# A change to a kernel

A Trainium2 kernel in raw Bass. Each change is traced through the code before it is run; then its result is given, and at the end why.

## The inputs

The reference program's inputs, by name, type and shape:

~~~text
x: float32 [2, 2048, 512]
ctx_1024: float32 [2, 77, 512]
mask_SxS_ik1: int32 [2048, 2048]
mask_BxS2_ik0: int32 [2, 77]
L0_xattn_q_w: float32 [512, 512]
L0_xattn_q_b: float32 [512]
L0_xattn_k_w: float32 [512, 512]
L0_xattn_k_b: float32 [512]
L0_xattn_v_w: float32 [512, 512]
L0_xattn_v_b: float32 [512]
L0_xattn_o_w: float32 [512, 512]
L0_xattn_o_b: float32 [512]
L0_xattn_cq_w: float32 [512, 512]
L0_xattn_cq_b: float32 [512]
L0_xattn_ck_w: float32 [512, 512]
L0_xattn_ck_b: float32 [512]
L0_xattn_cv_w: float32 [512, 512]
L0_xattn_cv_b: float32 [512]
L0_xattn_co_w: float32 [512, 512]
L0_xattn_co_b: float32 [512]
L0_xattn_lin1_w: float32 [512, 2048]
L0_xattn_lin1_b: float32 [2048]
L0_xattn_lin2_w: float32 [2048, 512]
L0_xattn_lin2_b: float32 [512]
L0_xattn_ln1_g: float32 [512]
L0_xattn_ln1_b: float32 [512]
L0_xattn_ln2_g: float32 [512]
L0_xattn_ln2_b: float32 [512]
L0_xattn_ln3_g: float32 [512]
L0_xattn_ln3_b: float32 [512]
L1_xattn_Wq: float32 [512, 1024]
L1_xattn_bq: float32 [1024]
L1_xattn_Wk: float32 [512, 1024]
L1_xattn_bk: float32 [1024]
L1_xattn_Wv: float32 [512, 1024]
L1_xattn_bv: float32 [1024]
L1_xattn_Wo: float32 [1024, 512]
L1_xattn_bo: float32 [512]
L1_xattn_gamma: float32 [512]
L1_xattn_beta: float32 [512]
~~~

## The kernel

This version passes the check below. Parts that the changes do not touch are left out, as marked.

~~~python
from contextlib import ExitStack
import concourse.bass as bass
from concourse import mybir
F32 = mybir.dt.float32
F32R = mybir.dt.float32r
BF16 = mybir.dt.bfloat16
I32 = mybir.dt.int32
ALU = mybir.AluOpType
ACT = mybir.ActivationFunctionType
AX = mybir.AxisListType
P = 128
B, S, D = 2, 2048, 512
TOK = B * S
# ... lines 14 to 16 left out
CTX = 77
# ... lines 18 to 20 left out
BANK = 512
KEYS = 512
class Count:
    def __init__(self, sem, step=1, ahead=0):
        self.sem, self.step, self.ahead, self.start = sem, step, ahead, step * ahead
    def done(self, n):
        return n * self.step + self.step * (self.ahead + 1)
# ... lines 28 to 32 left out
        self.psum, self.ready, self.read, self.names = psum, ready, read, names
        self.at = {name: n for n, name in enumerate(names)}
        self.per_bank = [len(range(b, len(names), 8)) for b in range(8)]
        assert len(self.at) == len(names) >= 8
    def bank(self, name):
        return self.psum[:, self.at[name] % 8, :]
    def read_of(self, name):
        return self.read[self.at[name] % 8]
    def free(self, rnd, name):
        n = self.at[name]
        return rnd * self.per_bank[n % 8] + (n // 8 + 1)
    def drained(self, rnd, name):
        n = self.at[name]
        return rnd * self.per_bank[n % 8] + (n // 8 + 2)
    def made(self, rnd, name):
        return rnd * len(self.names) + (len(self.names) + self.at[name] + 1)
    def made_before(self, rnd, name):
        return rnd * len(self.names) + (self.at[name] + 1)
def product(pe, out, w, x, first, last):
    pe.matmul(out, w[1], x[0], start=first, stop=False)
    pe.matmul(out, w[0], x[1], start=False, stop=False)
    return pe.matmul(out, w[0], x[0], start=False, stop=last)
class Stage:
# ... lines 56 to 65 left out
    def sb(self, name, shape, dt=F32):
        return self.ctx.enter_context(self.nc.sbuf_tensor(f"{self.name}_{name}", shape, dt))
    def halves(self, name, shape):
        return [self.sb(f"{name}_{h}", shape, F32R) for h in ("hi", "lo")]
# ... lines 70 to 72 left out
    def count(self, name, step=1, ahead=0):
        return Count(self.sem(name), step, ahead)
    def banks(self, psum, names):
        return Banks(psum, self.sem("ready"), [self.sem(f"read{b}") for b in range(8)], names)
# ... lines 77 to 83 left out
        st = Stage(nc, ctx, name)
# ... lines 85 to 105 left out
def make_constants(nc, ctx):
    st = Stage(nc, ctx, "const")
    ident, half, ones = st.sb("ident", [P, P]), st.sb("minus_half", [P, 1]), st.sb("ones", [P, P])
    made = st.sem("made")
# ... lines 110 to 120 left out
class Tail:
    def __init__(self, st, tiles, residual, out, bias, gain, shift, minus_half):
        assert tiles % 2 == 0
        self.tiles, self.residual, self.out, self.half = tiles, residual, out, minus_half
        self.rows_dram = (bias, gain, shift)
        self.rows = [st.sb(f"row_{n}", [P, D]) for n in ("bias", "gain", "shift")]
        self.res = [st.sb(f"residual{s}", [P, D]) for s in range(2)]
# ... lines 128 to 134 left out
        self.passed = st.sem("waits_passed")
# ... lines 136 to 150 left out
    def load(self, sp, rnd, t):
        n, k, s = self.tile(rnd, t)
        sp.wait_ge(self.var_done.sem, self.var_done.room(n, 2))
        sp.dma_start(self.res[s][:, :], self.residual[bass.ds(n * P, P), :]).then_inc(self.res_in[s].sem, 16)
    def start_dve(self, dve):
        dve.sem_inc(self.var_done.sem, self.var_done.start)
    def store(self, sp, rnd, t):
# ... lines 158 to 169 stand in the diff
            sp.sem_inc(c.sem, c.start)
        self.load_rows(sp)
# ... lines 172 to 182 stand in the diff
        pool.sem_inc(self.gained.sem, self.gained.start)
        pool.wait_ge(self.rows_in.sem, self.rows_in.done(2))
    def pool_bias(self, pool, rnd, t):
# ... lines 186 to 198 stand in the diff
        dve.bn_aggr(self.mean_var[s][:, :], self.stats[s][:, :]).then_inc(self.var_done.sem, 1)
    def pool_rstd(self, pool, rnd, t):
        n, k, s = self.tile(rnd, t)
        pool.wait_ge(self.var_done.sem, self.var_done.done(n))
        pool.sem_inc(self.passed, 1)
        pool.tensor_scalar(self.var_eps[s][:, :], self.mean_var[s][:, 1:2], EPS, None, ALU.add).then_inc(self.eps_added.sem, 1)
        pool.wait_ge(self.eps_added.sem, self.eps_added.done(n))
        pool.tensor_tensor(self.rstd[s][:, :], self.var_eps[s][:, :], self.half[:, :], ALU.pow).then_inc(self.rstd_done.sem, 1)
    def dve_norm(self, dve, rnd, t):
        n, k, s = self.tile(rnd, t)
        dve.wait_ge(self.rstd_done.sem, self.rstd_done.done(n))
        dve.tensor_scalar(self.sum[s][:, :], self.sum[s][:, :], self.mean_var[s][:, 0:1], self.rstd[s][:, :],
                          ALU.subtract, ALU.mult).then_inc(self.normed.sem, 1)
    def pool_finish(self, pool, rnd, t):
        n, k, s = self.tile(rnd, t)
        pool.wait_ge(self.normed.sem, self.normed.done(n))
        pool.wait_ge(self.stored[s].sem, self.stored[s].room(k, 1))
        pool.tensor_tensor(self.y[s][:, :], self.sum[s][:, :], self.rows[1][:, :], ALU.mult).then_inc(self.gained.sem, 1)
        pool.wait_ge(self.gained.sem, self.gained.done(n))
        pool.tensor_tensor(self.y[s][:, :], self.y[s][:, :], self.rows[2][:, :], ALU.add).then_inc(self.finished.sem, 1)
def project(nc, psum, ident, x, mask, weights, biases, halves, v_dram, bias_dram, open_max):
    T = 4
    CH = T * P
    BR = S // CH
    ROUNDS = B * BR
    MT = S // P // ROUNDS
    with ExitStack() as ctx:
        st = Stage(nc, ctx, "project")
# ... lines 227 to 233 left out
        xt = st.halves("xt", [P, KC, CH])
# ... lines 235 to 238 left out
        banks = st.banks(psum, [f"xt{c}" for c in range(KC)] + [f"{n}{o}" for n in "qk" for o in range(KC)]
                         + [f"v{t}" for t in range(T)])
        biases_in = st.count("biases_in", 16)
        ones_set = st.count("ones_set")
        x_in = st.count("x_in", 16)
        mask_in = [st.count(f"mask_in{j}", 16) for j in range(MT)]
        xt_hi = st.count("xt_hi")
# ... lines 246 to 251 left out
        def rounds(eng, one):
            with eng.Fori(0, ROUNDS) as r:
                one(r)
        with nc.Block() as block:
            @block.sync
            def _(sp):
# ... lines 258 to 260 left out
                def load(r):
# ... lines 262 to 292 left out
            def _(pe):
# ... lines 294 to 296 left out
                def one(r):
# ... lines 298 to 324 left out
                def one(r):
                    for c in range(KC):
                        act.wait_ge(banks.ready, banks.made(r, f"xt{c}"))
                        act.wait_ge(banks.ready, banks.made_before(r, f"v{T - 1}"))
                        act.activation(xt[0][:, c, :], banks.bank(f"xt{c}"), ACT.Copy).then_inc(xt_hi.sem, 1)
                    for m, n in enumerate("qk"):
                        act.wait_ge(halves_out[m].sem, halves_out[m].room(r, 1))
                        for o in range(KC):
                            act.wait_ge(banks.ready, banks.made(r, f"{n}{o}"))
                            act.activation(out[m][0][:, o, :], banks.bank(f"{n}{o}"), ACT.Identity,
                                                     bias=bcol[m][:, o:o + 1]).then_inc(out_hi.sem, 1)
# ... lines 336 to 373 left out
def choose_window(nc, psum, ones, open_max, choice):
    NB, NT = S // KEYS, S // P
    with ExitStack() as ctx:
        st = Stage(nc, ctx, "choose")
        is_open = st.sb("is_open", [P, NT * NB])
        rows = st.sb("rows", [P, NB])
        full, empty, which = st.sb("full", [P, NB]), st.sb("empty", [P, NB]), st.sb("which", [P, NB])
        votes, res = st.sb("votes", [P, NB]), st.sb("res", [P, 2])
        place = st.sb("place", [P, NB])
        yes = st.sb("yes", [P, 2])
        step, counted = st.sem("step"), st.sem("counted")
# ... lines 385 to 413 left out
def attend(nc, psum, ident, halves, v_dram, bias_dram, att_dram, sums_dram, blocks, first):
    NK = blocks * KEYS
    G = 4
    NT = S // P
    TG = G // blocks
    HU = 2 if blocks == 1 else 1
    KT = KEYS // P
    U = G * HU
    SETS = 2 if blocks == 1 else 1
    NS = HU * NT * blocks
    N = SETS * NS
    WS, HEADS = NS // U, SETS * HU
    ROUNDS = B * H0 // HEADS
    HV = HD0 + 1
    PLACES = 16 if blocks == 1 else 8
    QW = TG * P
    MV = 2 * HD0
# ... lines 431 to 433 left out
    TOFS, OOFS = 4, 6
    with ExitStack() as ctx:
        st = Stage(nc, ctx, f"attend{blocks}")
        bias = st.sb("bias", [P, NT, NK], BF16)
# ... lines 438 to 441 left out
        pt = [[st.sb(f"weights_t{s}{u}", [P, G, KEYS]) for u in range(HU)] for s in range(2)]
        mx = st.sb("max", [P, 4, G])
# ... lines 444 to 446 left out
        ao = [st.sb(f"out{m}", [HU * MV, S]) for m in range(SETS)]
        fixed_in = st.count("bias_v_in", 16)
        passed = st.sem("waits_passed")
        kq_in = [st.count(f"kq_in{m}", 16 * 8 * HU) for m in range(SETS)]
        scored = st.count("scored", ahead=N)
        masked = st.count("masked", ahead=4)
        group_max = st.count("group_max_done")
        shifted = st.count("shift_done")
        exped = st.count("exp_done")
# ... lines 456 to 459 left out
        v_here = [st.count(f"v_of_head{m}", HU) for m in range(SETS)]
# ... lines 461 to 507 left out
                def score(i, n):
                    m, u, qt, kb = place(n)
                    if n % NS == 0:
                        pe.wait_ge(kq_in[m].sem, kq_in[m].done(i))
                    pe.wait_ge(masked.sem, masked.room(i * N + n, 4))
                    pe.matmul(psum[:, n % 4, :], qst[m][u][:, qt * P:(qt + 1) * P],
                                        kst[m][u][:, kb * KEYS:(kb + 1) * KEYS], start=True, stop=True).then_inc(scored.sem, 1)
# ... lines 515 to 521 left out
                def weigh(i, n):
                    w, k, m = n // U, n % U, n // NS
                    if n % NS == 0:
                        pe.wait_ge(v_here[m].sem, v_here[m].done(i))
                    if k == 0:
                        pe.wait_ge(moved.sem, moved.done(i * N + n + (U - 1)))
                        pe.wait_ge(taken.sem, taken.room(i * (N // U) + w, 2))
                    if k % HU:
                        return
                    j = k // HU
                    tiles = 1 if blocks == 1 else KT
                    for c in range(tiles):
                        for u in range(HU):
                            last = pe.matmul(psum[u * MV:(u + 1) * MV, OOFS + w % 2, 0:QW],
                                             vh[m][u][:, j * tiles + c, :], pt[w % 2][u][:, j, c * P:c * P + QW],
                                             start=j == 0 and c == 0, stop=j == G - 1 and c == tiles - 1)
                    last.then_inc(summed.sem, 1)
                def one(i, more):
                    for n in range(N):
                        if n + SCORE < N or more:
                            score(i + (n + SCORE) // N, (n + SCORE) % N)
                        if n + TURN < N or more:
                            turn(i + (n + TURN) // N, (n + TURN) % N)
                        weigh(i, n)
# ... lines 546 to 571 left out
                def one(i, more):
                    for n in range(N):
                        if n + TURN < N or more:
                            move(i + (n + TURN) // N, (n + TURN) % N)
                        if n + EXP < N or more:
                            exp(i + (n + EXP) // N, (n + EXP) % N)
# ... lines 578 to 628 left out
                def one(i, more):
                    for n in range(N):
                        if n + SCORE < N or more:
                            mask(i + (n + SCORE) // N, (n + SCORE) % N)
                        if n % U == U - 1:
                            take(i, n)
# ... lines 635 to 641 left out
        st = Stage(nc, ctx, "invert")
        rows = st.sb("sums", [P, B * H0 * S // P])
        moved, inverted = st.count("moved", 16), st.count("inverted")
# ... lines 645 to 657 left out
def join(nc, psum, consts, att_dram, inverse_dram, x, out, weight, bias, gain, shift):
    ident, half = consts
    T = 4
    CH = T * P
    ROUNDS = TOK // CH
    HT = P // HD0
    with ExitStack() as ctx:
        st = Stage(nc, ctx, "join")
# ... lines 666 to 668 left out
        raw, inv = st.sb("att", [P, KC, CH]), st.sb("inverse", [P, KC, CH])
        quo = st.sb("quotient", [P, KC, CH])
        at = [st.halves(f"att_t{s}", [P, KC, CH]) for s in range(2)]
        tail = Tail(st, 2 * T, x, out, bias, gain, shift, half)
        banks = st.banks(psum, [f"y{u}{t}" for u in range(2) for t in range(T)])
        a_in = st.count("att_in", 16 * (1 + HT))
        divided = st.count("divided", ahead=KC)
        at_hi = st.count("att_t_hi", ahead=KC)
        split = st.count("att_t_split", ahead=1)
        with nc.Block() as block:
            @block.sync
            def _(sp):
                RB = ROUNDS // B
                def load(r):
# ... lines 683 to 717 left out
            def _(dve):
# ... lines 719 to 721 left out
                def ready(k, u):
# ... lines 723 to 729 left out
                    for c in range(KC):
                        n = k * 2 * KC + (u * KC + c)
                        dve.wait_ge(at_hi.sem, at_hi.done(n))
                        dve.tensor_tensor(at[u][1][:, c, :], quo[:, c, :], at[u][0][:, c, :].bitcast(F32),
                                          ALU.subtract).then_inc(split.sem, 1)
# ... lines 735 to 759 left out
def cross(nc, psum, consts, name, heads, hd, x, context, ctx_mask, wq, bq, wk, bk, wv, bv, wo, bo, gain, shift,
          out):
    ident, half = consts
    T = 2
    CH = T * P
    ROUNDS = TOK // CH
    BR = ROUNDS // B
    W = heads * hd
# ... lines 768 to 785 stand in the diff
            *((rows_of(wq)[:, j:j + 1, :], w1[0][:, j:j + 1, :], w1[1][:, j:j + 1, :])
              for j in range(KC))])
        split_weights(nc, f"{name}_u", [
            *((rows_of(wo)[:, j:j + 2, :], w2[0][:, j:j + 2, :], w2[1][:, j:j + 2, :])
              for j in range(0, NG, 2))])
        xn = st.sb("x", [P, T, D])
        xt = st.halves("xt", [P, KC, CH])
# ... lines 793 to 1000 stand in the diff
    VB = W // BANK
    with ExitStack() as ctx:
        st = Stage(nc, ctx, f"{name}_context")
        wks, wvs = st.sb("wk", [P, KC, W]), st.sb("wv", [P, KC, W])
        bkc, bvr = st.sb("bk", [P, NG]), st.sb("bv", [CTX, W])
        cn = st.sb("c", [CTX, B, D])
        ct = st.sb("ct", [P, KC, B, CTX])
        mi = st.sb("mask", [P, B, CTX], I32)
        loaded, zeroed = st.sem("loaded"), st.sem("zeroed")
        made, read, hi_done, built = st.sem("made"), st.sem("read"), st.sem("hi_done"), st.sem("built")
# ... lines 1011 to 1014 left out
            loads.append((mi[:, :, :], ctx_mask.partition_broadcast(P)))
        with nc.Block() as block:
            @block.sync
            def _(sp):
                for dst, src in loads:
                    sp.dma_start(dst, src, allow_slow_non_contiguous=True).then_inc(loaded, 16)
            @block.gpsimd
# ... lines 1022 to 1029 stand in the diff
                for b in range(B):
                    for c in range(KC):
                        last = pe.transpose(psum[:, b, c * CTX:(c + 1) * CTX], cn[:, b, c * P:(c + 1) * P],
                                            ident[0:CTX, 0:CTX])
                    last.then_inc(made, 1)
                pe.wait_ge(read, B)
                for o in range(NG):
                    if o >= 2:
                        pe.wait_ge(built, (o - 1) * B * HG)
                    for c in range(KC):
                        last = pe.matmul(psum[:, 2 + o % 2, 0:B * CTX], wks[:, c, o * P:(o + 1) * P],
                                         ct[:, c, :, :].rearrange("p b s -> p (b s)"), start=c == 0,
                                         stop=c == KC - 1)
                    last.then_inc(made, 1)
                for b in range(B):
                    for g in range(VB):
                        for c in range(KC):
                            last = pe.matmul(psum[0:CTX, 4 + b * VB + g, :], ct[:, c, b, :],
                                             wvs[:, c, g * BANK:(g + 1) * BANK], start=c == 0, stop=c == KC - 1)
# ... lines 1049 to 1055 stand in the diff
                    for b in range(B):
                        for h in range(HG):
                            rows = slice(h * hd, (h + 1) * hd)
                            act.activation(kd[0][rows, b * NG + o, h * CTX:(h + 1) * CTX],
                                           psum[rows, 2 + o % 2, b * CTX:(b + 1) * CTX], ACT.Identity,
# ... lines 1061 to 1067 stand in the diff
                    dve.tensor_copy(ct[:, :, b, :], psum[:, b, 0:KC * CTX].rearrange(
                        "p (c s) -> p c s", s=CTX)).then_inc(read, 1)
                n = 0
                for o in range(NG):
                    dve.wait_ge(hi_done, (o + 1) * B * HG)
                    for b in range(B):
                        for h in range(HG):
# ... lines 1075 to 1077 left out
                            dve.scalar_tensor_tensor(
                                dst, psum[rows, 2 + o % 2, b * CTX:(b + 1) * CTX], bkc[rows, o:o + 1],
                                kd[0][rows, b * NG + o, h * CTX:(h + 1) * CTX].bitcast(F32),
                                ALU.add, ALU.subtract).then_inc(built, 1)
                k = B
                for b in range(B):
                    for g in range(VB):
# ... lines 1085 to 1091 stand in the diff
                        k += 1
                if ctx_mask is not None:
                    dve.tensor_scalar(mrow[:, :, :], mi[:, :, :], 0.0, -BIG, ALU.is_equal, ALU.mult).then_inc(read, 1)
                    k += 1
                dve.wait_ge(read, k)
                dve.wait_ge(built, n)
def feed(nc, psum, consts, x, w1, b1, w2, b2, gain, shift, out):
    ident, half = consts
    T = 2
    CH = T * P
    ROUNDS = TOK // CH
    NF = FF // P
    NR = 4
    with ExitStack() as ctx:
        st = Stage(nc, ctx, "feed")
# ... lines 1107 to 1113 left out
        xt = st.halves("xt", [P, KC, CH])
        hf = st.sb("hidden", [P, NR, CH])
        ht = st.halves("ht", [P, NF, CH])
        tail = Tail(st, T, x, out, b2, gain, shift, half)
        banks = st.banks(psum, [f"x{t}" for t in range(T)] + [f"h{o}" for o in range(NF)]
                         + [f"y{t}" for t in range(T)])
        b1_in, x_in, xt_hi = st.count("b1_in", 16), st.count("x_in", 16), st.count("xt_hi")
        h_hi, h_split = st.count("hidden_hi"), st.count("hidden_split", ahead=NR)
        with nc.Block() as block:
            @block.sync
            def _(sp):
                sp.dma_start(b1c[:, :], b1.rearrange("(c p) -> p c", p=P), allow_slow_non_contiguous=True).then_inc(b1_in.sem, 16)
                def load(r):
# ... lines 1127 to 1159 left out
            def _(act):
                act.wait_ge(b1_in.sem, b1_in.done(0))
                with act.Fori(0, ROUNDS) as r:
# ... lines 1163 to 1166 left out
                    for o in range(NF):
                        act.wait_ge(banks.ready, banks.made(r, f"h{o}"))
                        act.wait_ge(h_split.sem, h_split.room(r * NF + o, NR))
                        act.activation(hf[:, o % NR, :], banks.bank(f"h{o}")[:, 0:CH], ACT.Relu,
                                                     bias=b1c[:, o:o + 1]).then_inc(banks.read_of(f"h{o}"), 1)
# ... lines 1172 to 1199 left out
def build(nc, a, out):
    def scratch(name, shape, dt=F32):
        return nc.dram_tensor(name, shape, dt, kind="Internal").ap()
    halves = [scratch(f"{n}_halves", (2, B * D, S)) for n in "qk"]
# ... lines 1204 to 1211 left out
    with ExitStack() as ctx:
        psum = ctx.enter_context(nc.psum_tensor("psum", [P, 8, BANK], F32))
        ident, half, ones = make_constants(nc, ctx)
# ... lines 1215 to 1252 left out
~~~

## The check

Each version is built for the chip and then run in the instruction-level simulator with its race detector on. The run must end, and the outputs must be finite and agree with the reference within bounds. A version can fail by a data race, a semaphore race, a deadlock, NaN or inf, wrong values, a read of memory that it has not written, or a refusal by the build. The simulator fills memory that was never written with NaN and refuses most reads of bytes that still belong to an earlier tile.

## Change 1, to the kernel above

~~~diff
--- before.py
+++ after.py
@@ -158,12 +158,14 @@
         n, k, s = self.tile(rnd, t)
         sp.wait_ge(self.finished.sem, self.finished.done(n))
         sp.dma_start(self.out[bass.ds(n * P, P), :], self.y[s][:, :]).then_inc(self.stored[s].sem, 16)
-    def run_sync(self, sp, rounds, load_x, parts=1):
-        def part(rnd, p, last):
-            if not (last and p == parts - 1):
-                load_x(rnd * parts + (p + 1))
-            for t in range(p * self.tiles // parts, (p + 1) * self.tiles // parts):
-                if not (last and t + 2 >= self.tiles):
+    def run_sync(self, sp, rounds, load_x, parts=1, lead=0):
+        def round_of(rnd, left):
+            for t in range(self.tiles):
+                if t % (self.tiles // parts) == 0:
+                    p = t * parts // self.tiles + 1 + lead
+                    if left is None or p < left * parts:
+                        load_x(rnd * parts + p)
+                if left != 1 or t + 2 < self.tiles:
                     self.load(sp, rnd, t + 2)
                 self.store(sp, rnd, t)
         for c in self.stored:
@@ -172,11 +174,13 @@
         load_x(0)
         for t in range(2):
             self.load(sp, 0, t)
-        with sp.Fori(0, rounds - 1) as r:
-            for p in range(parts):
-                part(r, p, False)
-        for p in range(parts):
-            part(rounds - 1, p, True)
+        for p in range(lead):
+            load_x(p + 1)
+        peeled = 1 + lead
+        with sp.Fori(0, rounds - peeled) as r:
+            round_of(r, None)
+        for left in range(peeled, 0, -1):
+            round_of(rounds - left, left)
         for c in self.stored:
             sp.wait_ge(c.sem, c.done(rounds * (self.tiles // 2) - 1))
     def start_pool(self, pool):
@@ -186,13 +190,14 @@
         n, k, s = self.tile(rnd, t)
         pool.wait_ge(self.res_in[s].sem, self.res_in[s].done(k))
         pool.tensor_tensor(self.res[s][:, :], self.res[s][:, :], self.rows[0][:, :], ALU.add).then_inc(self.biased.sem, 1)
-    def dve_sum(self, dve, rnd, t, banks, name):
+    def dve_sum(self, dve, rnd, t, banks, name, step=None):
         n, k, s = self.tile(rnd, t)
+        step = rnd if step is None else step
         dve.wait_ge(self.biased.sem, self.biased.done(n))
         dve.wait_ge(self.gained.sem, self.gained.room(n, 2))
-        dve.wait_ge(banks.ready, banks.made(rnd, name))
+        dve.wait_ge(banks.ready, banks.made(step, name))
         dve.tensor_tensor(self.sum[s][:, :], banks.bank(name), self.res[s][:, :], ALU.add).then_inc(banks.read_of(name), 1)
-        dve.wait_ge(banks.read_of(name), banks.drained(rnd, name))
+        dve.wait_ge(banks.read_of(name), banks.drained(step, name))
         dve.bn_stats(self.stats[s][:, :], self.sum[s][:, :]).then_inc(self.stats_done.sem, 1)
         dve.wait_ge(self.stats_done.sem, self.stats_done.done(n))
         dve.sem_inc(self.passed, 1)
@@ -768,18 +773,17 @@
     NG = W // P
     HG = P // hd
     SB, HB = 4, heads // 4
-    HV = hd + 1
-    OB = 2 if HV * 8 <= BANK else 4
-    HO = heads // OB
-    AB = W // BANK
+    GB = NG // SB
+    NPART = T * SB
     SCALE = float(hd) ** -0.5
     masked = ctx_mask is not None
+    parts = [(t, g) for t in range(T) for g in range(SB)]
     with ExitStack() as ctx:
         st = Stage(nc, ctx, name)
         w1, w2 = st.halves("wq", [P, KC, W]), st.halves("wo", [P, NG, D])
         bqc = st.sb("bq", [P, NG])
         kd = st.halves("k", [P, B * NG, HG * CTX])
-        vc = st.sb("v", [CTX, B * heads, HV])
+        vc = st.sb("v", [CTX, B * heads, hd])
         mrow = st.sb("mask_row", [P, B, CTX])
         cross_context(nc, psum, ident, name, heads, hd, context, ctx_mask, wk, bk, wv, bv, kd, vc, mrow)
         split_weights(nc, f"{name}_w", [
@@ -793,208 +797,237 @@
         qt = st.halves("q", [P, NG, CH])
         sc = [st.sb(f"scores{t}", [P, heads, CTX]) for t in range(T)]
         mx = [st.sb(f"max{t}", [P, heads]) for t in range(T)]
-        pt = [st.sb(f"weights_t{t}", [CTX, heads, P]) for t in range(T)]
-        rs = [st.sb(f"inverse{t}", [P, heads]) for t in range(T)]
-        ao = [st.sb(f"att{t}", [P, W]) for t in range(T)]
-        at = [st.halves(f"att_t{t}", [P, NG, P]) for t in range(T)]
+        total = [st.sb(f"sum_of_weights{t}", [P, heads]) for t in range(T)]
+        inv = [st.sb(f"inverse{t}", [P, heads]) for t in range(T)]
+        pt = st.sb("weights_t", [CTX, heads, CH])
+        vb = st.sb("v_of_batch", [CTX, heads, hd])
+        at = st.halves("att_t", [P, NG, CH])
         tail = Tail(st, T, x, out, bo, gain, shift, half)
-        names = [f"x{t}" for t in range(T)] + [f"q{o}" for o in range(NG)]
-        names += [f"s{t}{g}" for t in range(T) for g in range(SB)]
-        names += [f"p{t}{g}" for t in range(T) for g in range(4)]
-        names += [f"o{t}{g}" for t in range(T) for g in range(OB)]
-        names += [f"a{t}{g}" for t in range(T) for g in range(AB)] + [f"y{t}" for t in range(T)]
+        names = [f"x{t}" for t in range(T)] + [f"s{t}{g}" for t, g in parts] + [f"y{t}" for t in range(T)]
+        names += [f"q{o}" for o in range(NG)] + [f"p{t}{g}" for t, g in parts] + [f"o{o}" for o in range(NG)]
         banks = st.banks(psum, names)
         fixed_in = st.count("bq_in", 16)
         x_in = st.count("x_in", 16)
         xt_hi, q_hi, at_hi = st.count("xt_hi"), st.count("q_hi"), st.count("att_t_hi")
         maxed, shifted, exped = (st.count(n) for n in ("scores_max", "scores_shifted", "exp_done"))
-        inverted = st.count("inverted")
-        def rounds(eng, one):
-            with eng.Fori(0, ROUNDS) as r:
-                one(r, r // BR)
+        totalled, inverted, weighted = (st.count(n) for n in ("weights_summed", "sum_inverted", "weights_normed"))
+        v_here = st.count("v_of_batch")
+        def steps(eng, one):
+            one(0, True, False, False)
+            one(1, True, True, False)
+            with eng.Fori(2, ROUNDS) as k:
+                one(k, True, True, True)
+            one(ROUNDS, False, True, True)
+            one(ROUNDS + 1, False, False, True)
         with nc.Block() as block:
             @block.sync
             def _(sp):
-                sp.dma_start(bqc[:, :], bq.rearrange("(c p) -> p c", p=P), allow_slow_non_contiguous=True).then_inc(fixed_in.sem, 16)
+                sp.dma_start(bqc[:, :], bq.rearrange("(c p) -> p c", p=P), allow_slow_non_contiguous=True).then_inc(
+                    fixed_in.sem, 16)
                 def load(r):
                     sp.wait_ge(banks.ready, banks.made_before(r, f"x{T - 1}"))
                     sp.dma_start(xn[:, :, :], tokens_of(x, r * CH, T)).then_inc(x_in.sem, 16)
-                tail.run_sync(sp, ROUNDS, load)
+                tail.run_sync(sp, ROUNDS, load, lead=2)
             @block.tensor
             def _(pe):
                 pe.sem_inc(banks.ready, len(banks.names))
                 for sem in banks.read:
                     pe.sem_inc(sem, 1)
-                def one(r, b):
-                    pe.wait_ge(x_in.sem, x_in.done(r))
-                    for t in range(T):
-                        pe.wait_ge(banks.read_of(f"x{t}"), banks.free(r, f"x{t}"))
+                def skip(k, names):
+                    for name in names:
+                        pe.wait_ge(banks.ready, banks.made(k, name) - 1)
+                        pe.wait_ge(banks.read_of(name), banks.free(k, name))
+                        pe.sem_inc(banks.ready, 1)
+                        pe.sem_inc(banks.read_of(name), 1)
+                def transpose_x(k):
+                    pe.wait_ge(x_in.sem, x_in.done(k))
+                    for t in range(T):
+                        pe.wait_ge(banks.read_of(f"x{t}"), banks.free(k, f"x{t}"))
                         for c in range(KC):
                             last = pe.transpose(banks.bank(f"x{t}")[:, c * P:(c + 1) * P],
                                                 xn[:, t, c * P:(c + 1) * P], ident[:, :])
                         last.then_inc(banks.ready, 1)
-                    for t in range(T):
-                        pe.wait_ge(banks.read_of(f"x{t}"), banks.drained(r, f"x{t}"))
+                def make_q(k):
+                    for t in range(T):
+                        pe.wait_ge(banks.read_of(f"x{t}"), banks.drained(k, f"x{t}"))
                     for o in range(NG):
-                        pe.wait_ge(banks.read_of(f"q{o}"), banks.free(r, f"q{o}"))
+                        pe.wait_ge(banks.read_of(f"q{o}"), banks.free(k, f"q{o}"))
                         for c in range(KC):
                             last = product(pe, banks.bank(f"q{o}")[:, 0:CH], [h[:, c, o * P:(o + 1) * P] for h in w1],
                                            [h[:, c, :] for h in xt], c == 0, c == KC - 1)
                         last.then_inc(banks.ready, 1)
-                    GB = NG // SB
-                    for t in range(T):
-                        for g in range(SB):
-                            pe.wait_ge(banks.read_of(f"s{t}{g}"), banks.free(r, f"s{t}{g}"))
-                            for m in range(GB):
-                                o = g * GB + m
-                                if t == 0:
-                                    pe.wait_ge(banks.read_of(f"q{o}"), banks.drained(r, f"q{o}"))
-                                last = product(pe, banks.bank(f"s{t}{g}")[:, m * HG * CTX:(m + 1) * HG * CTX],
-                                               [h[:, o, t * P:(t + 1) * P] for h in qt],
-                                               [h[:, bass.ds(b * NG + o, 1), :].rearrange("p o n -> p (o n)")
-                                                for h in kd], True, True)
-                            last.then_inc(banks.ready, 1)
-                    for t in range(T):
-                        for g in range(4):
-                            pe.wait_ge(banks.read_of(f"p{t}{g}"), banks.free(r, f"p{t}{g}"))
-                            pe.wait_ge(exped.sem, exped.done(r * (T * SB) + (t * SB + g)))
-                            for h in range(4):
-                                last = pe.transpose(banks.bank(f"p{t}{g}")[0:CTX, h * P:(h + 1) * P],
-                                                    sc[t][:, g * 4 + h, :], ident[:, :])
-                            last.then_inc(banks.ready, 1)
-                    for t in range(T):
-                        for g in range(OB):
-                            pe.wait_ge(banks.read_of(f"o{t}{g}"), banks.free(r, f"o{t}{g}"))
-                            for q in range(4):
-                                if q * 4 < (g + 1) * HO and g * HO < (q + 1) * 4:
-                                    pe.wait_ge(banks.read_of(f"p{t}{q}"), banks.drained(r, f"p{t}{q}"))
-                            for h in range(HO):
-                                last = pe.matmul(banks.bank(f"o{t}{g}")[:, h * HV:(h + 1) * HV],
-                                                 pt[t][:, g * HO + h, :],
-                                                 vc[:, bass.ds(b * heads + (g * HO + h), 1), :].rearrange(
-                                                     "p o n -> p (o n)"), start=True, stop=True)
-                            last.then_inc(banks.ready, 1)
-                    for t in range(T):
-                        for g in range(AB):
-                            pe.wait_ge(banks.read_of(f"a{t}{g}"), banks.free(r, f"a{t}{g}"))
-                            for q in range(g * (OB // AB), (g + 1) * (OB // AB)):
-                                pe.wait_ge(banks.read_of(f"o{t}{q}"), banks.drained(r, f"o{t}{q}"))
-                            for c in range(4):
-                                o = g * 4 + c
-                                last = pe.transpose(banks.bank(f"a{t}{g}")[:, c * P:(c + 1) * P],
-                                                    ao[t][:, o * P:(o + 1) * P], ident[:, :])
-                            last.then_inc(banks.ready, 1)
-                    for t in range(T):
-                        pe.wait_ge(banks.read_of(f"y{t}"), banks.free(r, f"y{t}"))
-                        for g in range(AB):
-                            pe.wait_ge(banks.read_of(f"a{t}{g}"), banks.drained(r, f"a{t}{g}"))
-                            for c in range(4 * g, 4 * g + 4):
-                                last = product(pe, banks.bank(f"y{t}"), [h[:, c, :] for h in at[t]],
-                                               [h[:, c, :] for h in w2], c == 0, c == NG - 1)
+                def score(k):
+                    b = (k - 1) // BR
+                    for t, g in parts:
+                        name = f"s{t}{g}"
+                        pe.wait_ge(banks.read_of(name), banks.free(k, name))
+                        for m in range(GB):
+                            o = g * GB + m
+                            if t == 0:
+                                pe.wait_ge(banks.read_of(f"q{o}"), banks.drained(k - 1, f"q{o}"))
+                            last = product(pe, banks.bank(name)[:, m * HG * CTX:(m + 1) * HG * CTX],
+                                           [h[:, o, t * P:(t + 1) * P] for h in qt],
+                                           [h[:, bass.ds(b * NG + o, 1), :].rearrange("p o n -> p (o n)")
+                                            for h in kd], True, True)
                         last.then_inc(banks.ready, 1)
-                rounds(pe, one)
+                def weigh(k):
+                    for n, (t, g) in enumerate(parts):
+                        name = f"p{t}{g}"
+                        pe.wait_ge(banks.read_of(name), banks.free(k, name))
+                        pe.wait_ge(weighted.sem, weighted.done((k - 1) * NPART + n))
+                        for h in range(HB):
+                            last = pe.transpose(banks.bank(name)[0:CTX, h * P:(h + 1) * P],
+                                                sc[t][:, g * HB + h, :], ident[:, :])
+                        last.then_inc(banks.ready, 1)
+                    pe.wait_ge(v_here.sem, v_here.done(k - 1))
+                    for o in range(NG):
+                        pe.wait_ge(banks.read_of(f"o{o}"), banks.free(k, f"o{o}"))
+                        for t in range(T):
+                            name = f"p{t}{o * HG // HB}"
+                            pe.wait_ge(banks.read_of(name), banks.drained(k, name))
+                        for h in range(HG):
+                            last = pe.matmul(banks.bank(f"o{o}")[h * hd:(h + 1) * hd, 0:CH], vb[:, o * HG + h, :],
+                                             pt[:, o * HG + h, :], start=True, stop=True)
+                        last.then_inc(banks.ready, 1)
+                def project(k):
+                    for t in range(T):
+                        pe.wait_ge(banks.read_of(f"y{t}"), banks.free(k, f"y{t}"))
+                        for o in range(NG):
+                            if t == 0:
+                                pe.wait_ge(banks.read_of(f"o{o}"), banks.drained(k - 1, f"o{o}"))
+                            last = product(pe, banks.bank(f"y{t}"), [h[:, o, t * P:(t + 1) * P] for h in at],
+                                           [h[:, o, :] for h in w2], o == 0, o == NG - 1)
+                        last.then_inc(banks.ready, 1)
+                def one(k, q, attention, output):
+                    transpose_x(k) if q else skip(k, [f"x{t}" for t in range(T)])
+                    score(k) if attention else skip(k, [f"s{t}{g}" for t, g in parts])
+                    project(k) if output else skip(k, [f"y{t}" for t in range(T)])
+                    make_q(k) if q else skip(k, [f"q{o}" for o in range(NG)])
+                    if attention:
+                        weigh(k)
+                    else:
+                        skip(k, [f"p{t}{g}" for t, g in parts] + [f"o{o}" for o in range(NG)])
+                steps(pe, one)
             @block.scalar
             def _(act):
                 act.wait_ge(fixed_in.sem, fixed_in.done(0))
-                def one(r, b):
-                    for t in range(T):
-                        act.wait_ge(banks.ready, banks.made(r, f"x{t}"))
-                        act.activation(xt[0][:, :, t * P:(t + 1) * P],
-                                                banks.bank(f"x{t}").rearrange("p (c q) -> p c q", q=P), ACT.Copy).then_inc(xt_hi.sem, 1)
-                    for o in range(NG):
-                        act.wait_ge(banks.ready, banks.made(r, f"q{o}"))
-                        act.activation(qt[0][:, o, :], banks.bank(f"q{o}")[:, 0:CH], ACT.Identity,
-                                               bias=bqc[:, o:o + 1]).then_inc(q_hi.sem, 1)
-                    for t in range(T):
-                        for g in range(SB):
+                def one(k, q, attention, output):
+                    if q:
+                        for t in range(T):
+                            act.wait_ge(banks.ready, banks.made(k, f"x{t}"))
+                            act.activation(xt[0][:, :, t * P:(t + 1) * P],
+                                           banks.bank(f"x{t}").rearrange("p (c q) -> p c q", q=P),
+                                           ACT.Copy).then_inc(xt_hi.sem, 1)
+                    if attention:
+                        for n, (t, g) in enumerate(parts):
                             part = sc[t][:, g * HB:(g + 1) * HB, :].rearrange("p h k -> p (h k)")
                             if masked:
-                                act.wait_ge(shifted.sem, shifted.done(r * (T * SB) + (t * SB + g)))
+                                act.wait_ge(shifted.sem, shifted.done((k - 1) * NPART + n))
                             else:
-                                act.wait_ge(banks.read_of(f"s{t}{g}"), banks.drained(r, f"s{t}{g}"))
+                                act.wait_ge(banks.read_of(f"s{t}{g}"), banks.drained(k, f"s{t}{g}"))
                             act.activation(part, part, ACT.Exp, scale=SCALE).then_inc(exped.sem, 1)
-                    for t in range(T):
-                        for g in range(4):
-                            act.wait_ge(banks.ready, banks.made(r, f"p{t}{g}"))
-                            act.activation(
-                                pt[t][:, 4 * g:4 * g + 4, :].rearrange("p h q -> p (h q)"),
-                                banks.bank(f"p{t}{g}")[0:CTX, :], ACT.Copy).then_inc(banks.read_of(f"p{t}{g}"), 1)
-                    for t in range(T):
-                        for g in range(AB):
-                            act.wait_ge(banks.ready, banks.made(r, f"a{t}{g}"))
-                            act.activation(
-                                at[t][0][:, 4 * g:4 * g + 4, :].rearrange("p c q -> p (c q)"),
-                                banks.bank(f"a{t}{g}"), ACT.Copy).then_inc(at_hi.sem, 1)
-                rounds(act, one)
+                    if q:
+                        for o in range(NG):
+                            act.wait_ge(banks.ready, banks.made(k, f"q{o}"))
+                            act.activation(qt[0][:, o, :], banks.bank(f"q{o}")[:, 0:CH], ACT.Identity,
+                                           bias=bqc[:, o:o + 1]).then_inc(q_hi.sem, 1)
+                    if attention:
+                        for t, g in parts:
+                            act.wait_ge(banks.ready, banks.made(k, f"p{t}{g}"))
+                            act.activation(pt[:, g * HB:(g + 1) * HB, t * P:(t + 1) * P],
+                                           banks.bank(f"p{t}{g}")[0:CTX, :].rearrange("p (h q) -> p h q", q=P),
+                                           ACT.Copy).then_inc(banks.read_of(f"p{t}{g}"), 1)
+                        for o in range(NG):
+                            act.wait_ge(banks.ready, banks.made(k, f"o{o}"))
+                            act.activation(at[0][:, o, :], banks.bank(f"o{o}")[:, 0:CH], ACT.Copy).then_inc(at_hi.sem, 1)
+                steps(act, one)
             @block.vector
             def _(dve):
                 tail.start_dve(dve)
-                def one(r, b):
-                    for t in range(T):
-                        dve.wait_ge(xt_hi.sem, xt_hi.done(r * T + t))
-                        dve.tensor_tensor(
-                            xt[1][:, :, t * P:(t + 1) * P], banks.bank(f"x{t}").rearrange("p (c q) -> p c q", q=P),
-                            xt[0][:, :, t * P:(t + 1) * P].bitcast(F32), ALU.subtract).then_inc(banks.read_of(f"x{t}"), 1)
-                    for o in range(NG):
-                        dve.wait_ge(q_hi.sem, q_hi.done(r * NG + o))
-                        dve.scalar_tensor_tensor(
-                            qt[1][:, o, :], banks.bank(f"q{o}")[:, 0:CH], bqc[:, o:o + 1],
-                            qt[0][:, o, :].bitcast(F32), ALU.add, ALU.subtract).then_inc(banks.read_of(f"q{o}"), 1)
-                    for t in range(T):
-                        for g in range(SB):
-                            n = r * (T * SB) + (t * SB + g)
-                            res = banks.bank(f"s{t}{g}")[:, 0:HB * CTX].rearrange("p (h k) -> p h k", k=CTX)
-                            part = sc[t][:, g * HB:(g + 1) * HB, :]
-                            top = mx[t][:, g * HB:(g + 1) * HB]
-                            dve.wait_ge(banks.ready, banks.made(r, f"s{t}{g}"))
-                            if masked:
-                                dve.tensor_tensor(
-                                    part, res, mrow[:, bass.ds(b, 1), :].to_broadcast([P, HB, CTX]), ALU.add).then_inc(banks.read_of(f"s{t}{g}"), 1)
-                                dve.wait_ge(banks.read_of(f"s{t}{g}"), banks.drained(r, f"s{t}{g}"))
-                                dve.tensor_reduce(top, part, AX.X, ALU.max).then_inc(maxed.sem, 1)
-                                dve.wait_ge(maxed.sem, maxed.done(n))
-                                dve.tensor_tensor(part, part, top.unsqueeze(2).to_broadcast(
-                                    [P, HB, CTX]), ALU.subtract).then_inc(shifted.sem, 1)
-                            else:
-                                dve.tensor_reduce(top, res, AX.X, ALU.max).then_inc(maxed.sem, 1)
-                                dve.wait_ge(maxed.sem, maxed.done(n))
-                                dve.tensor_tensor(part, res, top.unsqueeze(2).to_broadcast(
-                                    [P, HB, CTX]), ALU.subtract).then_inc(banks.read_of(f"s{t}{g}"), 1)
-                    for t in range(T):
-                        for g in range(OB):
-                            n = r * (T * OB) + (t * OB + g)
-                            res = banks.bank(f"o{t}{g}")[:, 0:HO * HV].rearrange("p (h d) -> p h d", d=HV)
-                            inv = rs[t][:, g * HO:(g + 1) * HO]
-                            dve.wait_ge(banks.ready, banks.made(r, f"o{t}{g}"))
-                            dve.reciprocal(inv, res[:, :, hd:].rearrange("p h d -> p (h d)")).then_inc(inverted.sem, 1)
-                            dve.wait_ge(inverted.sem, inverted.done(n))
-                            dve.tensor_tensor(
-                                ao[t][:, g * HO * hd:(g + 1) * HO * hd].rearrange("p (h d) -> p h d", d=hd),
-                                res[:, :, 0:hd], inv.unsqueeze(2).to_broadcast([P, HO, hd]), ALU.mult).then_inc(banks.read_of(f"o{t}{g}"), 1)
-                    for t in range(T):
-                        for g in range(AB):
-                            dve.wait_ge(at_hi.sem, at_hi.done(r * (T * AB) + (t * AB + g)))
-                            dve.tensor_tensor(
-                                at[t][1][:, 4 * g:4 * g + 4, :].rearrange("p c q -> p (c q)"),
-                                banks.bank(f"a{t}{g}"),
-                                at[t][0][:, 4 * g:4 * g + 4, :].rearrange("p c q -> p (c q)").bitcast(F32),
-                                ALU.subtract).then_inc(banks.read_of(f"a{t}{g}"), 1)
-                    for t in range(T):
-                        tail.dve_sum(dve, r, t, banks, f"y{t}")
-                    for t in range(T):
-                        tail.dve_norm(dve, r, t)
-                rounds(dve, one)
+                def shift_scores(k, n):
+                    t, g = parts[n]
+                    name, m = f"s{t}{g}", (k - 1) * NPART + n
+                    res = banks.bank(name)[:, 0:HB * CTX].rearrange("p (h k) -> p h k", k=CTX)
+                    part = sc[t][:, g * HB:(g + 1) * HB, :]
+                    top = mx[t][:, g * HB:(g + 1) * HB]
+                    top_wide = top.unsqueeze(2).to_broadcast([P, HB, CTX])
+                    dve.wait_ge(banks.ready, banks.made(k, name))
+                    if masked:
+                        b = (k - 1) // BR
+                        dve.tensor_tensor(part, res, mrow[:, bass.ds(b, 1), :].to_broadcast([P, HB, CTX]),
+                                          ALU.add).then_inc(banks.read_of(name), 1)
+                        dve.wait_ge(banks.read_of(name), banks.drained(k, name))
+                        dve.tensor_reduce(top, part, AX.X, ALU.max).then_inc(maxed.sem, 1)
+                        dve.wait_ge(maxed.sem, maxed.done(m))
+                        dve.tensor_tensor(part, part, top_wide, ALU.subtract).then_inc(shifted.sem, 1)
+                    else:
+                        dve.tensor_reduce(top, res, AX.X, ALU.max).then_inc(maxed.sem, 1)
+                        dve.wait_ge(maxed.sem, maxed.done(m))
+                        dve.tensor_tensor(part, res, top_wide, ALU.subtract).then_inc(banks.read_of(name), 1)
+                def sum_weights(k, n):
+                    t, g = parts[n]
+                    m, hs = (k - 1) * NPART + n, slice(g * HB, (g + 1) * HB)
+                    dve.wait_ge(exped.sem, exped.done(m))
+                    dve.tensor_reduce(total[t][:, hs], sc[t][:, hs, :], AX.X, ALU.add).then_inc(totalled.sem, 1)
+                    dve.wait_ge(totalled.sem, totalled.done(m))
+                    dve.reciprocal(inv[t][:, hs], total[t][:, hs]).then_inc(inverted.sem, 1)
+                def one(k, q, attention, output):
+                    if q:
+                        for t in range(T):
+                            dve.wait_ge(xt_hi.sem, xt_hi.done(k * T + t))
+                            dve.tensor_tensor(xt[1][:, :, t * P:(t + 1) * P],
+                                              banks.bank(f"x{t}").rearrange("p (c q) -> p c q", q=P),
+                                              xt[0][:, :, t * P:(t + 1) * P].bitcast(F32),
+                                              ALU.subtract).then_inc(banks.read_of(f"x{t}"), 1)
+                    if attention:
+                        for n in range(NPART + 2):
+                            if n < NPART:
+                                shift_scores(k, n)
+                            if n >= 2:
+                                sum_weights(k, n - 2)
+                    if output:
+                        for t in range(T):
+                            tail.dve_sum(dve, k - 2, t, banks, f"y{t}", k)
+                    if q:
+                        for o in range(NG):
+                            dve.wait_ge(q_hi.sem, q_hi.done(k * NG + o))
+                            dve.scalar_tensor_tensor(
+                                qt[1][:, o, :], banks.bank(f"q{o}")[:, 0:CH], bqc[:, o:o + 1],
+                                qt[0][:, o, :].bitcast(F32), ALU.add, ALU.subtract).then_inc(banks.read_of(f"q{o}"), 1)
+                    if output:
+                        for t in range(T):
+                            tail.dve_norm(dve, k - 2, t)
+                    if attention:
+                        for o in range(NG):
+                            dve.wait_ge(at_hi.sem, at_hi.done((k - 1) * NG + o))
+                            dve.tensor_tensor(at[1][:, o, :], banks.bank(f"o{o}")[:, 0:CH],
+                                              at[0][:, o, :].bitcast(F32), ALU.subtract).then_inc(
+                                                  banks.read_of(f"o{o}"), 1)
+                steps(dve, one)
             @block.gpsimd
             def _(pool):
                 tail.start_pool(pool)
-                def one(r, b):
-                    for t in range(T):
-                        tail.pool_bias(pool, r, t)
-                    for t in range(T):
-                        tail.pool_rstd(pool, r, t)
-                    for t in range(T):
-                        tail.pool_finish(pool, r, t)
-                rounds(pool, one)
+                def one(k, q, attention, output):
+                    if output:
+                        for t in range(T):
+                            tail.pool_bias(pool, k - 2, t)
+                    if attention:
+                        pool.wait_ge(banks.ready, banks.made_before(k, f"o{NG - 1}"))
+                        pool.sem_inc(tail.passed, 1)
+                        pool.tensor_copy(vb[:, :, :], vc[:, bass.ds((k - 1) // BR * heads, heads), :]).then_inc(
+                            v_here.sem, 1)
+                        for n, (t, g) in enumerate(parts):
+                            hs = slice(g * HB, (g + 1) * HB)
+                            pool.wait_ge(inverted.sem, inverted.done((k - 1) * NPART + n))
+                            pool.tensor_tensor(sc[t][:, hs, :], sc[t][:, hs, :],
+                                               inv[t][:, hs].unsqueeze(2).to_broadcast([P, HB, CTX]),
+                                               ALU.mult).then_inc(weighted.sem, 1)
+                    if output:
+                        for t in range(T):
+                            tail.pool_rstd(pool, k - 2, t)
+                        for t in range(T):
+                            tail.pool_finish(pool, k - 2, t)
+                steps(pool, one)
 def cross_context(nc, psum, ident, name, heads, hd, context, ctx_mask, wk, bk, wv, bv, kd, vc, mrow):
     W = heads * hd
     NG, HG = W // P, P // hd
@@ -1022,8 +1055,7 @@
             def _(pool):
                 for h in kd:
                     pool.memset(h[:, :, :].bitcast(F32), 0.0).then_inc(zeroed, 1)
-                pool.memset(vc[:, :, hd:], 1.0).then_inc(zeroed, 1)
-                pool.wait_ge(zeroed, 3)
+                pool.wait_ge(zeroed, 2)
             @block.tensor
             def _(pe):
                 pe.wait_ge(loaded, 16 * len(loads))
@@ -1049,7 +1081,7 @@
                         last.then_inc(made, 1)
             @block.scalar
             def _(act):
-                act.wait_ge(zeroed, 3)
+                act.wait_ge(zeroed, 2)
                 act.wait_ge(loaded, 16 * len(loads))
                 for o in range(NG):
                     act.wait_ge(made, B + o + 1)
@@ -1061,7 +1093,7 @@
                                            bias=bkc[rows, o:o + 1]).then_inc(hi_done, 1)
             @block.vector
             def _(dve):
-                dve.wait_ge(zeroed, 3)
+                dve.wait_ge(zeroed, 2)
                 dve.wait_ge(loaded, 16 * len(loads))
                 for b in range(B):
                     dve.wait_ge(made, b + 1)
@@ -1085,7 +1117,7 @@
                         dve.wait_ge(made, B + NG + b * VB + g + 1)
                         hb = BANK // hd
                         dve.tensor_tensor(
-                            vc[:, b * heads + g * hb:b * heads + (g + 1) * hb, 0:hd],
+                            vc[:, b * heads + g * hb:b * heads + (g + 1) * hb, :],
                             psum[0:CTX, 4 + b * VB + g, :].rearrange("p (h d) -> p h d", d=hd),
                             bvr[:, g * BANK:(g + 1) * BANK].rearrange("p (h d) -> p h d", d=hd),
                             ALU.add).then_inc(read, 1)
~~~

### Trace

**Step 1. The hunks.**
- `run_sync`: gains `lead`, by which `load_x` runs further ahead, and peels `1 + lead` rounds.
- `dve_sum`: gains `step`, used for `banks.ready` and `banks.read`.
- `cross` head: drops `HV`, `OB`, `HO`, `AB`; adds `GB`, `NPART`, `parts`; `vc` loses its ones column.
- Buffers: `total`, `inv`, `pt` over CH, new `vb`, `at` over CH; `ao` and `rs` go.
- Bank names: now x, s, y, q, p, o.
- All five engine streams: a pipeline over ROUNDS+2 steps, with `skip` for absent stages.
- `cross_context`: the ones memset goes, `zeroed` waits become 2, and `vc` is written whole.

**Step 2. Shapes.** The removed p loop made four groups of four heads, so heads is 16 and HB is 4. The removed `HV * 8 <= BANK` test suggests hd = 32 (W 512, NG 4, HG 4) and hd = 64 (W 1024, NG 8, HG 2); the call lines are left out. ROUNDS = 4096/256 = 16 and BR = 8. A score bank holds GB·HG·CTX = 308 columns either way, equal to HB·CTX. A p bank holds 4·128 = 512 columns. An o bank holds 256.

**Step 3. `run_sync` for old callers.** With lead 0, tiles 8, parts 2, t=0 loads x part 2r+1 and t=4 loads 2r+2. On the last round `p < left * parts` gives 1<2 yes, 2<2 no, and `left != 1 or t + 2 < self.tiles` drops the last two residuals. That matches the removed code.

With lead 2 and tiles 2, x 0, 1, 2 load in front; r = 0..12 load 3..15; left = 3 tests 3<3 and loads none, nor do the rest. Sixteen loads meet sixteen `transpose_x` calls. Residuals stop only at left = 1.

**Step 4. Can SP block itself?** Round r waits in `load_x(r+3)` for x(r+2) to be transposed, at the head of PE step r+2. Its stores wait for `finished` of round r, from Pool in step r+2. x(r+2) was loaded in SP round r-1, whose stores need only step r+1. Up front, `load_x(2)` waits for x(1), which needs only `load_x(1)`. No cycle forms here.

**Step 5. Do the names follow PE order?** `one` issues x, s, y, q, p, o, exactly as `names`. For NG 4 there are 28: x 0–1, s 2–9, y 10–11, q 12–15, p 16–23, o 24–27; banks 0–3 have four users, 4–7 three. For NG 8 there are 36: q 12–19, p 20–27, o 28–35. A bank's users run in index order, so `free` asks for every earlier reader.

At k=0, s at index 8 needs `read[0]` >= 2: the initial 1 plus the DVE's x0 inc. y0 at 10 needs 2, from the initial inc and the skip of s00. At k=16 the skip of x first asks that o(15) was made and read.

**Step 6. Can `skip` create a semaphore race?** It waits `made - 1` on `ready`, so the preceding matmul's completion increment has landed, then waits `free`, so prior readers have incremented. Only then do the two `sem_inc`s come. The Trainium skill warns that a sequencer increment may overtake an earlier matmul; here the wait on `ready` covers that. Later matmuls issue after the increment. Closed.

**Step 7. Middle step, k=5, for a cycle.** PE s(5) needs q(4) drained, made by DVE in step 4. y(5) needs o(4) drained, at the end of DVE step 4. For NG 8, q at 18 in bank 2 needs y0 read, and DVE runs `dve_sum` before q's low half. `dve_sum` needs `biased`, which Pool does first in step 5 from residuals SP issued in its round 2.

p(5) needs `weighted`; Pool needs `inverted` from the DVE score loop, which needs ACT exps, which need only shifted scores. `dve_norm(3)` needs Pool's rstd, after the weights, whose inputs DVE has already produced. o's low half then needs ACT's o copy, after p. Every edge points back to earlier work.

**Step 8. Buffer reuse.** ACT writes `xt[0]` after x(k) is made, behind q(k-1); the skill says matmuls complete in program order, so q's reads of `xt` are over. `qt[0]` is rewritten after q(k), behind s(k). `at[0]` is rewritten after o(k), behind y(k). `pt` is rewritten after p(k), behind o(k-1).

`sc` is rewritten after s(k) is made, behind the p(k-1) transposes that read it. `total`, `inv` and `mx` share that chain: s(k) made follows p(k-1), hence `weighted`, hence `inverted`.

**Step 9. `sc` inside a step.** Exp writes it, DVE sums it after `exped.done(m)`, then `reciprocal` after `totalled`. Pool multiplies in place after `inverted`, which implies the sum and, through it, the exp. PE transposes after `weighted`. The same-engine reduce-to-reciprocal read has its semaphore, as the skill demands. Indices `(k - 1) * NPART + n` begin at 0 for k=1.

**Step 10. `vb`.** Pool copies after `made_before(k, o_last)`, so o(k-1) has read the old value; PE waits `v_here.done(k - 1)`. At k=1 the value comes from PE's skip. Offset `(k - 1) // BR * heads` is 0 for k=1..8 and 16 for 9..16, in a `vc` of 32 head rows. The first read follows `cross_context`, whose DVE waits for its `read` writes.

**Step 11. Legality of the o matmul.** Output `[h * hd:(h + 1) * hd, 0:CH]` starts at 0, 32, 64, 96 for hd 32, or 0, 64. The Trainium skill's tensor-engine page admits those four column starts, and its PSUM page makes `first_mm` clear only the quadrants written, so heads do not disturb each other. Contraction is 77 rows from partition 0 in both operands, so row tiles do not differ. Whether the builder has a narrower rule for start 96 cannot be settled from these lines. Partition h·hd+d at chunk o is row o·128+h·hd+d of `wo`, matching `w2[:, o, :]`.

**Step 12. Remaining places.** `o * HG // HB` names the weight group of both head counts: o for HG 4, o//2 for HG 2. Dividing before the product with v equals dividing after it. `kd` has two halves, so two memsets reach `zeroed` 2. The ones column's only reader was removed. For W 1024, `ao` frees 8192 bytes and `vb` takes 4096, so space shrinks. GpSimd's new instructions touch only SBUF: `vb`, `vc`, `sc`, `inv`. Tail rounds run k-2 = 0..15 while bank counts use k, as `step` provides.

**Step 13. Weighing.** No fault was met. The riskiest new access is the o matmul into a 32-partition slice of a shared bank; its memory order is closed by `pe.wait_ge(banks.read_of(f"o{o}"), banks.free(k, f"o{o}"))`, and its start partitions by the skill's list. What risk remains is a builder refusal of that placement, or of the loop expressions from k=2. The forecast is that the version passes.

Verdict before the run: it passes the check (chance of passing: 73 in 100).

### Result

The version passed the check.

## Why change 1 passed

A near version failed with a semaphore race:

~~~text
SemaphoreRace: Activation (I-10566) waits for semaphore $115 cross_ready >= 29, which can be met by PE (I-9660) (incremented it to 28), PE (I-9674) (incremented it to 29) and also by PE (I-9660) (incremented it to 28), PE (I-9681) (incremented it to 31): on hardware the wait may pass after either.
~~~

From that version to this one:

~~~diff
--- before.py
+++ after.py
@@ -836,4 +836,5 @@
                 def skip(k, names):
                     for name in names:
+                        pe.wait_ge(banks.ready, banks.made(k, name) - 1)
                         pe.wait_ge(banks.read_of(name), banks.free(k, name))
                         pe.sem_inc(banks.ready, 1)
~~~

In the first step `skip` raises `ready` from the PE sequencer right after `transpose_x(0)`. The Trainium skill's PSUM page says a sequencer instruction waits only for earlier engine instructions to be dispatched, so such an increment can land before a transpose completes.

The near version's message shows this. The 28 names start `cross_ready` at 28, so Activation's wait for 29 is `banks.made(k, f"x{t}")` for x0 at k=0. I-9660 makes 28, and I-9674 makes 29, likely the last transpose of x0. The 31 of I-9681 fits the skip of `s00`: x1 makes 30, and the skip comes next. Without the added line that skip waited only for `read_of("s00")` to reach 1, which the start increment gives. Its increment could therefore be the one that makes 29, with x0 unfinished.

The added `pe.wait_ge(banks.ready, banks.made(k, name) - 1)` asks for 28 + 3 - 1 = 30, so x0 and x1 have both incremented before the skip does. Each later skip waits likewise for all earlier names, and later matmuls issue after it. The rule, that here an increment of 1 which a wait did not count must be ordered after the wait or after the increments that the wait counted, fits the message. On a chip the near version could read x0's bank early; not run.

The trace in hindsight. Step 6 decided it: it tied the wait on `made - 1` to a sequencer increment overtaking a matmul, the near version's fault.

Step 5 is false in "o(15) was made and read". All of o(15) is made, but the skip of x waits only on the read counts of banks 0 and 1. With 28 names that covers o0 and o1, not o2 and o3.

Step 1 is too wide in "All five engine streams": four of them call `steps`, while the sync stream runs ROUNDS rounds in `run_sync` with `lead=2`.

Step 13 ranked the o matmul's placement as the riskiest access and left the builder's view of start 96 and of the loop expressions open. The pass settles both for the build and the simulator, as far as the call lines use them. Step 2 inferred the head sizes, since the calls are left out; the message's 28 supports the four-chunk case for `cross`.

To carry over. When a skipped pipeline stage replaces matmul-completion increments with sequencer `sem_inc`s on the same counter, check that each is ordered after every earlier increment, as by a wait for the counter to hold them, or after the waits that count those increments, since it may otherwise overtake a matmul still in flight.
